# A change to a kernel

A Trainium2 kernel in raw Bass. Each change is traced through the code before it is run; then its result is given, and at the end why.

## The inputs

From the reference program:

~~~python
kernel_name = 'mk_adaln_d1_jaxref_r4_08cac4'
~~~

The reference program's inputs, by name, type and shape:

~~~text
L0_attn_X: float32 [2, 2048, 512]
L0_attn_S_n: float32 [2, 512]
L0_attn_W_Q: float32 [512, 512]
L0_attn_hh_b: float32 [512]
L0_attn_gn_weight: float32 [512]
L0_attn_gn_bias: float32 [512]
L0_ffn_lut: float32 [16]
L0_ffn_gate_idx: int32 [1376, 512]
L0_ffn_up_idx: int32 [1376, 512]
L0_ffn_down_idx: int32 [512, 1376]
L0_c: float32 [2, 512]
L0_wmod: float32 [512, 3072]
~~~

## The kernel

This version passes the check below. Parts that the changes do not touch are left out, as marked.

~~~python
from contextlib import ExitStack, contextmanager
import numpy as np
import concourse.bass as bass
from concourse import mybir
F32 = mybir.dt.float32
F16 = mybir.dt.float16
I32 = mybir.dt.int32
ALU = mybir.AluOpType
ACT = mybir.ActivationFunctionType
AX = mybir.AxisListType.X
RMAX = bass.bass_isa.ReduceOp.max
P = 128
BATCH, T, C = 2, 2048, 512
BLK = 512
A = BLK // P
K = C // P
NB = T // BLK
F = 1376
J = -(-F // P)
F_LAST = F - (J - 1) * P
GRP, GSZ = 32, 16
ROPE = 64
S = 2
G = BATCH * NB // S
LUT = 16
EPS = 1e-5
# ... lines 27 to 32 stand in the diff
        self.eng, self.sem, self.base, self.n = eng, sem, 0, 0
    def step(self, ins):
        ins.then_inc(self.sem, 1)
        self.n += 1
        self.eng.wait_ge(self.sem, self.base + self.n)
    @contextmanager
    def loop(self, first, end, per):
        start = self.base + self.n
        with self.eng.Fori(first, end) as i:
            self.base, self.n = start + (i - first) * per, 0
            yield i
            assert self.n == per, self.n
        self.base, self.n = start + (end - first) * per, 0
def reach(eng, sem, value):
    if not isinstance(value, int) or value > 0:
        eng.wait_ge(sem, value)
def build(nc, x, wq, hh_b, gn_w, gn_b, lut, idx, c_t, wmod, cos, sin, out):
    x2_dram = nc.dram_tensor("x2_dram", (BATCH, NB, P, A * C), F32, kind="Internal").ap()
    x_rows = x.rearrange("b (m p q) n -> b m p q n", p=P, q=A)
    x_toks = x.rearrange("b (m a p) n -> b m p a n", p=P, a=A)
    x2_rows = x2_dram.rearrange("b m p (q n) -> b m p q n", q=A)
    out_rows = out.rearrange("b (m p q) n -> b m p q n", p=P, q=A)
    with ExitStack() as ctx:
        def sb(name, shape, dt):
            return ctx.enter_context(nc.sbuf_tensor(name, shape, dt))
        def sem(name):
# ... lines 59 to 65 stand in the diff
        H = work[:, 0:A * C].rearrange("p (a n) -> p a n", a=A)
        hq_all = work[:, A * C:2 * A * C].bitcast(F16)
        hq = [hq_all[:, h * K * BLK:(h + 1) * K * BLK].rearrange("p (k n) -> p k n", k=K) for h in range(2)]
        R = [sb(f"R{i}", [P, A * C], F32) for i in range(2)]
        xa = sb("xa", [P, A, C], F32)
        h32 = sb("h32", [P, 2, BLK], F32)
        sq = sb("sq", [P, 2, BLK], F32)
        WQ = [sb(f"WQ{h}", [P, K, C], F16) for h in range(2)]
# ... lines 74 to 79 left out
        ident = sb("ident", [P, P], F32)
# ... lines 81 to 86 left out
        st = sb("st", [P, A, 6], F32)
        mv = sb("mv", [P, A, 2], F32)
        ls = sb("ls", [P, 5, A], F32)
        gs = sb("gs", [P, 4, A * GRP], F32)
        col = sb("col", [P, 16], F32)
        hd = sb("hd", [P, S, BLK], F32)
# ... lines 93 to 112 stand in the diff
        ln_stats = sem("ln_stats"); xn_ready = sem("xn_ready"); xt_ready = sem("xt_ready")
        h32_ready = sem("h32_ready"); hi_ready = sem("hi_ready"); lo_ready = sem("lo_ready")
# ... lines 115 to 121 stand in the diff
        block = ctx.enter_context(nc.Block())
        LN_A = [0, 1, 2, 3, 8, 9, 10, 11]
        LN_B = [4, 5, 6, 7, 12, 13, 14, 15]
        R_A = [0, 1, 2, 3, 6, 7, 8, 9]
# ... lines 126 to 135 stand in the diff
            def x2_of_block(b, q):
                return x2_dram.rearrange("b m p (q n) -> b q p m n", q=A)[b, q]
            sp.dma_start(cT[:], c_t).then_inc(const_in, 16)
            sp.dma_start(lutS[:], lut.partition_broadcast(P)).then_inc(const_in, 16)
            sp.dma_start(hhS[:], hh_b.partition_broadcast(P)).then_inc(const_in, 16)
            sp.dma_start(gnw[:], gn_w).then_inc(const_in, 16)
            sp.dma_start(gnb[:], gn_b).then_inc(const_in, 16)
            load_x(x_toks[0, 0], 0)
            wq_f32 = hid[0][:, 0:2 * K * C].bitcast(F32).rearrange("p (k n) -> p k n", k=K)
# ... lines 145 to 218 stand in the diff
            pool.wait_ge(id_zero, 1)
            nc.gpsimd.affine_select(out=ident[:], in_=ident[:], compare_op=ALU.not_equal, fill=1.0, base=0,
# ... lines 221 to 232 stand in the diff
                for k in range(K):
                    act.wait_ge(xt_ready, K * m + k + 1)
                    reach(act, lo_ready, K * m + max(k - 1, 0))
# ... lines 236 to 241 left out
                    nc.scalar.activation(dest[:, k], h32[:, k % 2], ACT.Copy).then_inc(hi_ready, 1)
            def tanh(n, a):
                act.wait_ge(pre_tanh, A * n + a + 1)
                nc.scalar.activation(H[:, a], H[:, a], ACT.Tanh, scale=c_isq).then_inc(tanh_ready, 1)
            def square(n, a):
                act.wait_ge(centered, A * n + a + 1)
                reach(act, sq_summed, A * n + max(a - 1, 0))
                nc.scalar.activation(sq[:, a % 2], H[:, a], ACT.Square).then_inc(squared, 1)
# ... lines 250 to 316 stand in the diff
            steps = Steps(dve, dstep)
            step = steps.step
            v = nc.vector
            def alone():
                v.memset(col[:, 15:16], 0.0)
            def rsqrt(x_, t_, y_):
                step(v.tensor_scalar(t_.bitcast(I32), x_.bitcast(I32), 1, None, ALU.logical_shift_right))
                step(v.tensor_scalar(y_.bitcast(I32), t_.bitcast(I32), -1.0, RSQRT_SEED, ALU.mult, ALU.add))
                for _ in range(3):
# ... lines 326 to 335 stand in the diff
                    ins = v.bn_aggr(mv[:, a], st[:, a])
                step(ins)
                reach(dve, xn_ready, m)
                step(v.tensor_scalar(ls[:, 0], mv[:, :, 1], EPS, None, ALU.add))
# ... lines 340 to 349 stand in the diff
                Q = bank(QY[a % 2])
                half = ROPE // 2
                at = (q * A + a) * half
# ... lines 353 to 374 left out
            def sum_squares(n, a):
                dve.wait_ge(squared, A * n + a + 1)
                v.tensor_reduce(gs[:, 1, a * GRP:(a + 1) * GRP], sq[:, a % 2].rearrange("p (g e) -> p g e", e=GSZ),
                                axis=AX, op=ALU.add).then_inc(sq_summed, 1)
            def group_scale(n, b):
                dve.wait_ge(sq_summed, A * n + A)
                step(v.tensor_scalar(gs[:, 1], gs[:, 1], 1.0 / GSZ, EPS, ALU.mult, ALU.add))
                rsqrt(gs[:, 1], gs[:, 2], gs[:, 3])
                r = gs[:, 3].rearrange("p (a g) -> p a g", a=A)
                ga = vec[:, GA, :, b].unsqueeze(2).broadcast_to((P, A, GRP))
                step(v.tensor_tensor(r, r, ga, ALU.mult))
# ... lines 386 to 397 stand in the diff
                    v.scalar_tensor_tensor(Rk, bank(TB[k % 2]), gnw[:, k:k + 1], Rk, ALU.mult, ALU.add) \
                     .then_inc(x2_ready, 1)
            def group_norm(n, q):
# ... lines 401 to 430 stand in the diff
            def hid_lo(g, j, s):
                u = (g * J + j) * S + s
                dve.wait_ge(hid_hi_ready, u + 1)
                at = bass.ds((j * S + s) * BLK, BLK)
                v.tensor_tensor(hid[1][:, at], hd[:, s], hid[0][:, at], ALU.subtract).then_inc(hid_ready, 1)
# ... lines 436 to 492 left out
                .then_inc(vec_ready, 1)
            for b in range(BATCH):
# ... lines 495 to 574 stand in the diff
                        reach(pe, h32_ready, K * m)
                        reach(pe, x2_ready, K * a_blocks)
                    else:
# ... lines 578 to 584 stand in the diff
                reach(pe, o_ready, y_before)
                for a in range(A):
                    reach(pe, q_taken, A * n + max(a - 1, 0))
                    for k in range(K):
                        for i, (wp, hp) in enumerate(SPLIT):
                            ins = nc.tensor.matmul(bank(QY[a % 2]), hq[hp][:, k, a * P:(a + 1) * P], WQ[wp][:, k],
                                                   start=(k == 0 and i == 0), stop=(k == K - 1 and i == 2))
                    ins.then_inc(q_ready, 1)
            def transpose_g(n, m):
                pe.wait_ge(g_ready, n + 1)
                pe.wait_ge(h32_ready, K * (m + 1))
                for k in range(K):
                    if k >= 2:
                        pe.wait_ge(x2_ready, K * n + k - 1)
                    for a in range(A):
                        ins = nc.tensor.transpose(bank(TB[k % 2])[:, a * P:(a + 1) * P],
                                                  H[:, a, k * P:(k + 1) * P], ident[:])
# ... lines 602 to 608 stand in the diff
                            at = (2 * j + t) * BLK + k * P
                            ins = nc.tensor.matmul(bank(GU[2 * s + t]), W[wp][:, bass.ds(at, P)], h2[hp][:, s, k],
                                                   start=(k == 0 and i == 0), stop=(k == K - 1 and i == 2))
                ins.then_inc(gu_ready, 1)
            def down(g, s, q, par):
# ... lines 614 to 621 left out
                ins.then_inc(y_ready, 1)
            def mod_vec(sections, slot):
                for s in sections:
                    pe.wait_ge(mod_in[s], 16)
# ... lines 626 to 632 stand in the diff
                pe.wait_ge(mod_in[s], 16)
# ... lines 634 to 698 stand in the diff
    angle = np.arange(T, dtype=np.float32)[:, None] * inv_freq[None, :]
    lay = lambda a: np.ascontiguousarray(
# ... lines 701 to 718 left out
~~~

## The check

Each version is built for the chip and then run in the instruction-level simulator with its race detector on. The run must end, and the outputs must be finite and agree with the reference within bounds. A version can fail by a data race, a semaphore race, a deadlock, NaN or inf, wrong values, a read of memory that it has not written, or a refusal by the build. The simulator fills memory that was never written with NaN and refuses most reads of bytes that still belong to an earlier tile. The race detector takes semaphore waits and drains, with what follows from them, as order. Queue order serves between TensorE's matmuls and transposes, except in the row-tile case below; on another engine it does not order a compute instruction's write after an earlier compute instruction's read, whatever the distance. It also counts as data races, when nothing orders them, two engines on one PSUM bank and 32-partition quadrant, reads included; two matmuls from different row tiles of one tiling mode into one bank and quadrant; and two Pool instructions in which different Q7 cores both read or both write the same 16 partitions, the cores being counted from each operand's start partition. A wait on an engine's compute instruction covers its earlier compute instructions. Most reads of SBUF or PSUM bytes last written under another tensor's name are refused, padding included.

## Change 1, to the kernel above

~~~diff
--- before.py
+++ after.py
@@ -27,6 +27,8 @@
 RSQRT_SEED = float(0x5F3759DF)
 EXP1 = float(1 << 23)
 SA, CA, GA, SB, CB, GB = range(6)
+NCH = 3 * J
+AHEAD = 4
 SPLIT = ((0, 0), (0, 1), (1, 0))
 class Steps:
     def __init__(self, eng, sem):
@@ -59,7 +61,9 @@
             return ctx.enter_context(nc.semaphore(name))
         w_all = sb("w_all", [P, 2 * 3 * J * BLK], F16)
         W = [w_all[:, h * 3 * J * BLK:(h + 1) * 3 * J * BLK] for h in range(2)]
-        mod_w = w_all[:, 0:2 * 6 * K * C].bitcast(F32).rearrange("p (s k n) -> p s k n", s=6, k=K)
+        MOD_AT = (0, 8, 16, 24, NCH + 16, NCH + 24)
+        mod_w = [w_all[:, at * BLK:at * BLK + 2 * K * C].bitcast(F32).rearrange("p (k n) -> p k n", k=K)
+                 for at in MOD_AT]
         hid = [sb(f"hid{h}", [P, J * S * BLK], F16) for h in range(2)]
         h2 = [sb(f"h2_{h}", [P, S, K, BLK], F16) for h in range(2)]
         work = sb("work", [P, 2 * A * C], F32)
@@ -93,20 +97,30 @@
         ps = ctx.enter_context(nc.psum_tensor("ps", [P, 8 * BLK], F32))
         def bank(i):
             return ps[:, i * BLK:(i + 1) * BLK]
-        GU, TB, QY, MASK = (0, 1, 2, 3), (4, 5), (6, 7), (4, 5, 6)
-        idxb = [h32[:, i, :].bitcast(I32) for i in range(2)]
-        bit = [sq[:, i, :].bitcast(I32) for i in range(2)]
-        pairs = [work[:, :].rearrange("p (g n) -> p g n", n=BLK)[:, g, :] for g in range(8)], \
-                [R[g // 4][:, g % 4 * BLK:(g % 4 + 1) * BLK] for g in range(8)]
+        GU, TB, QY = (0, 1, 2, 3), (4, 5), (6, 7)
+        h2_flat = [h.rearrange("p s k n -> p (s k n)").bitcast(F32) for h in h2]
+        def part(t, i):
+            return t[:, i * BLK:(i + 1) * BLK]
+        class Scratch:
+            def __init__(self, idx, bit, mask, pairs):
+                self.idx, self.bit = [i.bitcast(I32) for i in idx], [b.bitcast(I32) for b in bit]
+                self.mask, self.pairs = [m.bitcast(I32) for m in mask], pairs
+        in_attn = Scratch([part(h2_flat[0], i) for i in (0, 1)], [part(h2_flat[0], i) for i in (2, 3)],
+                          [part(h2_flat[1], i) for i in (0, 1, 2)],
+                          [[part(hid[i][:, :].bitcast(F32), g) for g in range(8)] for i in range(2)])
+        in_ffn = Scratch([h32[:, i] for i in range(2)], [sq[:, i] for i in range(2)], [xa[:, i] for i in range(3)],
+                         [[part(work, g) for g in range(8)], [part(R[g // 4], g % 4) for g in range(8)]])
+        def scratch(early):
+            return in_attn if early else in_ffn
         (c_wqmax, c_wqall, c_sq, c_isq, c_s, c_is, c_sh, c_kappa, c_kappa2, c_e, c_tmp) = \
             (col[:, i:i + 1] for i in range(11))
-        x_in = sem("x_in"); rows_in = [sem("rows_in0"), sem("rows_in1")]
+        x_in = sem("x_in"); x_in_h = sem("x_in_h"); rows_in = [sem("rows_in0"), sem("rows_in1")]
         wq_in = sem("wq_in"); const_in = sem("const_in"); rope_in = sem("rope_in")
         mod_in = [sem(f"mod_in{s}") for s in range(6)]
         idx_in = [sem("idx_in0"), sem("idx_in1")]
         x2_out = sem("x2_out"); y_out = sem("y_out")
         id_zero = sem("id_zero"); id_ready = sem("id_ready"); wq_all = sem("wq_all")
-        dstep = sem("dstep"); astep = sem("astep")
+        dstep = sem("dstep")
         silu_c = sem("silu_c"); vec_mm = sem("vec_mm"); row_mm = sem("row_mm")
         vec_ready = sem("vec_ready"); row_ready = sem("row_ready")
         wq_max = sem("wq_max"); wq_ready = sem("wq_ready"); scales_ready = sem("scales_ready")
@@ -115,7 +129,7 @@
         q_ready = sem("q_ready"); q_taken = sem("q_taken"); pre_tanh = sem("pre_tanh"); tanh_ready = sem("tanh_ready")
         centered = sem("centered"); squared = sem("squared"); sq_summed = sem("sq_summed")
         g_ready = sem("g_ready"); gt_ready = sem("gt_ready"); x2_ready = sem("x2_ready")
-        bit_ready = sem("bit_ready"); pairs_ready = sem("pairs_ready"); w_built = sem("w_built")
+        idx_used = sem("idx_used"); bit_ready = sem("bit_ready"); w_hi = sem("w_hi"); pairs_ready = sem("pairs_ready"); w_built = sem("w_built")
         gu_ready = sem("gu_ready"); silu_ready = sem("silu_ready"); hd_ready = sem("hd_ready")
         hid_hi_ready = sem("hid_hi_ready"); hid_ready = sem("hid_ready")
         y_ready = sem("y_ready"); o_ready = sem("o_ready")
@@ -126,10 +140,14 @@
         R_D = [4, 5, 10, 11, 12, 13, 14, 15]
         @block.sync
         def _(sp):
-            def load_x(src, m):
-                reach(sp, xt_ready, 4 * m)
-                sp.dma_start(xa[:], src).then_inc(x_in, 16)
-            def load_rows(r, src, count):
+            def load_x(src, m, tile=xa):
+                reach(sp, xt_ready, K * m if tile is xa else 0)
+                sp.dma_start(tile[:], src).then_inc(x_in if tile is xa else x_in_h, 16)
+            def load_idx(w, par, early):
+                reach(sp, idx_used, w - 1)
+                sp.dma_start(scratch(early).idx[par], idx[w] if isinstance(w, int) else
+                             idx[bass.ds(w, 1)].squeeze(0)).then_inc(idx_in[par], 16)
+            def load_rows(r, src):
                 sp.dma_start(R[r].rearrange("p (q n) -> p q n", q=A), src).then_inc(rows_in[r], 16)
             def rows_of_block(b, q):
                 return x.rearrange("b (m p q) n -> b q p m n", p=P, q=A)[b, q]
@@ -145,74 +163,85 @@
             sp.dma_start(wq_f32, wq.rearrange("(k p) n -> p k n", p=P)).then_inc(wq_in, 16)
             mod_v = wmod.rearrange("(k p) (s n) -> s p k n", p=P, s=6)
             for s in (SA, CA, GA):
-                sp.dma_start(mod_w[:, s], mod_v[s]).then_inc(mod_in[s], 16)
+                sp.dma_start(mod_w[s], mod_v[s]).then_inc(mod_in[s], 16)
             sp.dma_start(cosT[:], cos).then_inc(rope_in, 16)
             sp.dma_start(sinT[:], sin).then_inc(rope_in, 16)
-            load_rows(0, rows_of_block(0, 0), 0)
+            load_rows(0, rows_of_block(0, 0))
             for s in (SB, CB, GB):
-                sp.dma_start(mod_w[:, s], mod_v[s]).then_inc(mod_in[s], 16)
+                sp.dma_start(mod_w[s], mod_v[s]).then_inc(mod_in[s], 16)
+            load_idx(0, 0, True)
+            load_idx(1, 1, True)
             for q in range(NB):
-                n = q
                 if q + 1 < NB:
-                    load_x(x_toks[0, q + 1], LN_A[n] + 1)
-                    reach(sp, x2_out, 16 * n)
-                    load_rows((n + 1) % 2, rows_of_block(0, q + 1), 0)
-                sp.wait_ge(x2_ready, K * (n + 1))
-                if n:
-                    sp.wait_ge(x2_out, 16 * n)
-                sp.dma_start(x2_of_block(0, q), R[n % 2].rearrange("p (q n) -> p q n", q=A)).then_inc(x2_out, 16)
+                    load_x(x_toks[0, q + 1], q + 1)
+                    reach(sp, x2_out, 16 * q)
+                    load_rows((q + 1) % 2, rows_of_block(0, q + 1))
+                for i in range(2, AHEAD + 2):
+                    if i == AHEAD + 1:
+                        sp.wait_ge(x2_ready, K * (q + 1))
+                        sp.dma_start(x2_of_block(0, q), R[q % 2].rearrange("p (q n) -> p q n", q=A)) \
+                          .then_inc(x2_out, 16)
+                    w = AHEAD * q + i
+                    if w < AHEAD * NB:
+                        load_idx(w, w % 2, True)
             sp.wait_ge(x2_out, 16 * NB)
-            for s in range(S + 1):
-                load_x(x2_rows[0, s], LN_B[s])
-            for w in range(2):
-                if w == 0:
-                    sp.wait_ge(lo_ready, K * (LN_B[S - 1] + 1))
-                sp.dma_start(idxb[w], idx[w]).then_inc(idx_in[w], 16)
-            with sp.Fori(1, (3 * J + 1) // 2) as i:
-                for w in range(2):
-                    sp.wait_ge(w_built, 2 * i + w - 1)
-                    sp.dma_start(idxb[w], idx[bass.ds(2 * i + w, 1)].squeeze(0)).then_inc(idx_in[w], 16)
+            load_x(x2_rows[0, 0], LN_B[0])
+            load_x(x2_rows[0, 1], LN_B[1], H)
+            sp.wait_ge(lo_ready, K * (LN_B[1] + 1))
+            for w in (AHEAD * NB, AHEAD * NB + 1):
+                load_idx(w, w % 2, False)
+            with sp.Fori(AHEAD * NB // 2 + 1, NCH // 2) as i:
+                for par in range(2):
+                    load_idx(2 * i + par, par, False)
+            load_idx(NCH - 1, 0, False)
             def load_ffn_block(blk):
                 load_x(x2_rows[blk // NB, blk % NB], LN_B[blk])
+            def out_rows_of(g, s, first):
+                blk = g * S + s
+                with sp.Fori(first, first + A // 2) as q:
+                    sp.wait_ge(o_ready, blk * A + q + 1)
+                    sp.dma_start(out_rows[blk // NB, blk % NB, :, bass.ds(q, 1), :].squeeze(1),
+                                 R[R_D[blk] % 2][:, bass.ds(q * C, C)]).then_inc(y_out, 16)
             def down_io(g):
-                b = g * S // NB
-                if g + 1 < G:
-                    load_ffn_block((g + 1) * S + 1)
                 for s in range(S):
-                    r = R_D[g * S + s]
-                    m = (g * S + s) % NB
-                    with sp.Fori(0, A) as q:
-                        d = (g * S + s) * A + q
-                        sp.wait_ge(o_ready, d + 1)
-                        sp.dma_start(out_rows[b, m, :, bass.ds(q, 1), :].squeeze(1),
-                                     R[r % 2][:, bass.ds(q * C, C)]).then_inc(y_out, 16)
-                    sp.wait_ge(y_out, 16 * (g * S + s + 1) * A)
+                    out_rows_of(g, s, 0)
+                    if g + 1 < G and s == 0:
+                        load_ffn_block((g + 1) * S + 1)
+                    if g == 0 and s == 1:
+                        load_x(x_toks[1, 0], LN_A[NB])
+                    if g == 1 and s == 1:
+                        load_ffn_block(3 * S)
+                    out_rows_of(g, s, A // 2)
             def load_down_rows(g, s):
-                b = g * S // NB
-                load_rows(R_D[g * S + s] % 2, x2_rows[b, (g * S + s) % NB], 0)
+                blk = g * S + s
+                if g >= 2:
+                    sp.wait_ge(y_out, 16 * A * (blk - 1))
+                load_rows(R_D[blk] % 2, x2_rows[blk // NB, blk % NB])
             for g in range(G):
+                if g == 0:
+                    sp.wait_ge(w_built, NCH)
+                    load_ffn_block(S)
                 if g == 1:
                     for q in range(NB):
                         n = NB + q
                         if q == 0:
-                            load_x(x_toks[1, 0], LN_A[n])
-                            load_rows(R_A[n] % 2, rows_of_block(1, 0), 0)
+                            sp.wait_ge(y_out, 16 * A * (S - 1))
+                            load_rows(R_A[n] % 2, rows_of_block(1, 0))
                         if q + 1 < NB:
                             load_x(x_toks[1, q + 1], LN_A[n] + 1)
+                            if q == 0:
+                                sp.wait_ge(y_out, 16 * A * S)
                             reach(sp, x2_out, 16 * n)
-                            load_rows(R_A[n + 1] % 2, rows_of_block(1, q + 1), 0)
+                            load_rows(R_A[n + 1] % 2, rows_of_block(1, q + 1))
                         sp.wait_ge(x2_ready, K * (n + 1))
-                        sp.wait_ge(x2_out, 16 * n)
-                        sp.dma_start(x2_of_block(1, q), R[R_A[n] % 2].rearrange("p (q n) -> p q n", q=A)).then_inc(x2_out, 16)
+                        sp.dma_start(x2_of_block(1, q), R[R_A[n] % 2].rearrange("p (q n) -> p q n", q=A)) \
+                          .then_inc(x2_out, 16)
                     sp.wait_ge(x2_out, 16 * BATCH * NB)
                     load_ffn_block(2 * S)
-                if g == 2:
-                    load_ffn_block(3 * S)
-                if g == 0:
-                    sp.wait_ge(w_built, 3 * J)
                 for s in range(S):
                     load_down_rows(g, s)
                 down_io(g)
+            sp.wait_ge(y_out, 16 * A * BATCH * NB)
         @block.gpsimd
         def _(pool):
             nc.gpsimd.memset(ident[:], 0.0).then_inc(id_zero, 1)
@@ -221,12 +250,42 @@
                                     pattern=[[-1, P]], channel_multiplier=1).then_inc(id_ready, 1)
             pool.wait_ge(wq_max, 1)
             nc.gpsimd.partition_all_reduce(c_wqall, c_wqmax, P, RMAX).then_inc(wq_all, 1)
+            def split_lo(m, hi, lo):
+                for k in range(K):
+                    pool.wait_ge(hi_ready, K * m + k + 1)
+                    nc.gpsimd.tensor_tensor(lo[:, k], h32[:, k % 2], hi[:, k], ALU.subtract).then_inc(lo_ready, 1)
+            def table_lo(w, par, early):
+                pool.wait_ge(w_hi, w + 1)
+                hi, lo = (W[h][:, bass.ds(w * BLK, BLK)] for h in range(2))
+                nc.gpsimd.tensor_tensor(lo, scratch(early).pairs[par][0], hi, ALU.subtract).then_inc(w_built, 1)
+            split_lo(0, hq[0], hq[1])
+            with pool.Fori(0, NB - 1) as q:
+                table_lo(AHEAD * q, 0, True)
+                split_lo(q + 1, hq[0], hq[1])
+                for i in range(1, AHEAD):
+                    table_lo(AHEAD * q + i, i % 2, True)
+            for w in range(AHEAD * (NB - 1), AHEAD * NB):
+                table_lo(w, w % 2, True)
+            for s in range(S):
+                split_lo(LN_B[s], h2[0][:, s], h2[1][:, s])
+            with pool.Fori(AHEAD * NB // 2, NCH // 2) as i:
+                for par in range(2):
+                    table_lo(2 * i + par, par, False)
+            table_lo(NCH - 1, 0, False)
+            for g in range(G):
+                if g == 1:
+                    split_lo(LN_A[NB], hq[0], hq[1])
+                    with pool.Fori(LN_A[NB] + 1, LN_A[2 * NB - 1] + 1) as m:
+                        split_lo(m, hq[0], hq[1])
+                if g + 1 < G:
+                    for s in range(S):
+                        split_lo(LN_B[(g + 1) * S + s], h2[0][:, s], h2[1][:, s])
         @block.scalar
         def _(act):
-            def norm(m):
+            def norm(m, x_=xa):
                 act.wait_ge(ln_stats, m + 1)
                 for a in range(A):
-                    ins = nc.scalar.activation(xa[:, a], xa[:, a], ACT.Identity,
+                    ins = nc.scalar.activation(x_[:, a], x_[:, a], ACT.Identity,
                                                bias=ls[:, 3, a:a + 1], scale=ls[:, 2, a:a + 1])
                 ins.then_inc(xn_ready, 1)
             def affine(m, scale, shift, b, dest, dest_free):
@@ -250,67 +309,94 @@
             def silu(g, j, s):
                 u = (g * J + j) * S + s
                 act.wait_ge(gu_ready, u + 1)
-                reach(act, hd_ready, u - 1 if g or s else u)
+                reach(act, hd_ready, u - 1)
                 nc.scalar.activation(sg[:, s], bank(GU[2 * s]), ACT.Silu, scale=c_is).then_inc(silu_ready, 1)
             def hid_hi(g, j, s):
                 u = (g * J + j) * S + s
                 act.wait_ge(hd_ready, u + 1)
                 nc.scalar.activation(hid[0][:, bass.ds((j * S + s) * BLK, BLK)], hd[:, s], ACT.Copy) \
                   .then_inc(hid_hi_ready, 1)
-            def pair_tables(w, par):
+            def pair_tables(w, par, early):
                 act.wait_ge(bit_ready, w + 1)
                 reach(act, w_built, w - 1)
+                s_ = scratch(early)
                 for g in range(8):
-                    ins = nc.scalar.activation(pairs[par][g], bit[par], ACT.Identity,
+                    ins = nc.scalar.activation(s_.pairs[par][g], s_.bit[par], ACT.Identity,
                                                bias=lutS[:, 2 * g:2 * g + 1], scale=lutD[:, g:g + 1])
                 ins.then_inc(pairs_ready, 1)
+            def tanh_squares(n):
+                tanh(n, 0); tanh(n, 1); square(n, 0); tanh(n, 2)
+                square(n, 1); tanh(n, 3); square(n, 2); square(n, 3)
             act.wait_ge(const_in, 80)
             nc.scalar.activation(cT[:], cT[:], ACT.Silu).then_inc(silu_c, 1)
             act.wait_ge(vec_ready, 1)
-            with act.Fori(0, NB) as q:
-                norm(q)
-                affine(q, CA, SA, 0, hq[0], lambda: act.wait_ge(q_ready, A * q))
-                tanh(q, 0); tanh(q, 1); square(q, 0); tanh(q, 2)
-                square(q, 1); tanh(q, 3); square(q, 2); square(q, 3)
+            norm(0)
+            affine(0, CA, SA, 0, hq[0], lambda: None)
+            pair_tables(0, 0, True)
+            with act.Fori(0, NB - 1) as q:
+                norm(q + 1)
+                pair_tables(AHEAD * q + 1, 1, True)
+                tanh_squares(q)
+                affine(q + 1, CA, SA, 0, hq[0], lambda: act.wait_ge(q_ready, A * q + A))
+                for i in range(2, AHEAD + 1):
+                    pair_tables(AHEAD * q + i, i % 2, True)
+            w = AHEAD * (NB - 1)
+            pair_tables(w + 1, 1, True)
+            tanh_squares(NB - 1)
+            for i in range(2, AHEAD):
+                pair_tables(w + i, i % 2, True)
             act.wait_ge(vec_ready, 2)
+            act.wait_ge(w_built, AHEAD * NB)
             for s in range(S):
-                norm(LN_B[s])
+                norm(LN_B[s], H if s else xa)
                 affine(LN_B[s], CB, SB, 0, h2[0][:, s], lambda: None)
-            norm(LN_B[S])
-            for w in range(3):
-                pair_tables(w, w % 2)
-            with act.Fori(0, (J - 1) // 2) as it:
-                for jj in range(2):
-                    for t in range(3):
-                        w = 3 + 3 * jj + t
-                        pair_tables(6 * it + w, w % 2)
-                    j = 2 * it + jj
-                    silu(0, j, 0); silu(0, j, 1); hid_hi(0, j, 0); hid_hi(0, j, 1)
-            silu(0, J - 1, 0); silu(0, J - 1, 1); hid_hi(0, J - 1, 0); hid_hi(0, J - 1, 1)
+            first = AHEAD * NB
+            pair_tables(first, 0, False)
+            def tables_units(j):
+                for s in range(S):
+                    silu(0, j, s)
+                    pair_tables(first + 2 * j + s + 1, (s + 1) % 2, False)
+                    hid_hi(0, j, s)
+            tables_units(0)
+            with act.Fori(1, (NCH - 1 - first) // 2) as j:
+                tables_units(j)
+            with act.Fori((NCH - 1 - first) // 2, J) as j:
+                for s in range(S):
+                    silu(0, j, s)
+                    hid_hi(0, j, s)
+            def gate_units(g, first, end):
+                with act.Fori(first, end) as j:
+                    for s in range(S):
+                        silu(g, j, s)
+                        hid_hi(g, j, s)
             for g in range(G):
                 if g == 1:
-                    with act.Fori(0, NB) as q:
+                    norm(LN_A[NB])
+                    gate_units(g, 0, 1)
+                    affine(LN_A[NB], CA, SA, 1, hq[0], lambda: None)
+                    gate_units(g, 1, 2)
+                    def attn_unit(q, i):
+                        j = 2 + 2 * q + i // S
+                        silu(g, j, i % S)
+                        hid_hi(g, j, i % S)
+                    with act.Fori(0, NB - 1) as q:
                         n, m = NB + q, LN_A[NB] + q
-                        norm(m)
-                        silu(g, 2 * q, 0); hid_hi(g, 2 * q, 0)
-                        affine(m, CA, SA, 1, hq[0], lambda: act.wait_ge(q_ready, A * n))
-                        silu(g, 2 * q, 1); hid_hi(g, 2 * q, 1)
-                        tanh(n, 0); tanh(n, 1); square(n, 0); tanh(n, 2)
-                        square(n, 1); tanh(n, 3); square(n, 2); square(n, 3)
-                        silu(g, 2 * q + 1, 0); hid_hi(g, 2 * q + 1, 0)
-                        silu(g, 2 * q + 1, 1); hid_hi(g, 2 * q + 1, 1)
-                if g > 0:
-                    if g + 1 < G:
-                        norm(LN_B[(g + 1) * S])
-                    with act.Fori(2 * NB if g == 1 else 0, J) as j:
-                        for s in range(S):
-                            silu(g, j, s)
-                            hid_hi(g, j, s)
+                        norm(m + 1)
+                        tanh_squares(n)
+                        attn_unit(q, 0)
+                        affine(m + 1, CA, SA, 1, hq[0], lambda: act.wait_ge(q_ready, A * n + A))
+                        for i in range(1, 2 * S):
+                            attn_unit(q, i)
+                    tanh_squares(2 * NB - 1)
+                    for i in range(2 * S):
+                        attn_unit(NB - 1, i)
+                    gate_units(g, 2 + 2 * NB, J)
+                if g > 1:
+                    gate_units(g, 0, J)
                 if g + 1 < G:
                     for s in range(S):
                         blk = (g + 1) * S + s
-                        if s:
-                            norm(LN_B[blk])
+                        norm(LN_B[blk])
                         affine(LN_B[blk], CB, SB, blk // NB, h2[0][:, s], lambda: None)
         @block.vector
         def _(dve):
@@ -326,10 +412,14 @@
                     step(v.tensor_tensor(t_, y_, y_, ALU.mult))
                     step(v.scalar_tensor_tensor(t_, t_, -0.5, x_, ALU.mult, ALU.mult))
                     step(v.scalar_tensor_tensor(y_, t_, 1.5, y_, ALU.add, ALU.mult))
-            def stats(m):
-                dve.wait_ge(x_in, 16 * m + 16)
+            def stats(m, x_=xa):
+                if x_ is xa:
+                    late = not isinstance(m, int) or m > LN_B[1]
+                    dve.wait_ge(x_in, 16 * m + (0 if late else 16))
+                else:
+                    dve.wait_ge(x_in_h, 16)
                 for a in range(A):
-                    ins = v.bn_stats(st[:, a], xa[:, a])
+                    ins = v.bn_stats(st[:, a], x_[:, a])
                 step(ins)
                 alone()
                 for a in range(A):
@@ -340,10 +430,6 @@
                 rsqrt(ls[:, 0], ls[:, 1], ls[:, 2])
                 v.scalar_tensor_tensor(ls[:, 3], mv[:, :, 0], -1.0, ls[:, 2], ALU.mult, ALU.mult) \
                  .then_inc(ln_stats, 1)
-            def split_lo(m, hi, lo):
-                for k in range(K):
-                    dve.wait_ge(hi_ready, K * m + k + 1)
-                    v.tensor_tensor(lo[:, k], h32[:, k % 2], hi[:, k], ALU.subtract).then_inc(lo_ready, 1)
             def rope_relu(n, q, a):
                 reach(dve, pre_tanh, A * n + a)
                 dve.wait_ge(q_ready, A * n + a + 1)
@@ -386,12 +472,13 @@
                 Hg = H.rearrange("p a (g e) -> p (a g) e", e=GSZ)
                 v.tensor_tensor(Hg, Hg, gs[:, 3].unsqueeze(2).broadcast_to((P, A * GRP, GSZ)), ALU.mult) \
                  .then_inc(g_ready, 1)
-            def residual(n, b, r, loads):
+            def rows_ready(n, b, r, loads):
                 dve.wait_ge(rows_in[r], 16 * loads)
                 for k in range(K):
                     Rk = R[r][:, k * C:(k + 1) * C]
                     ins = v.scalar_tensor_tensor(Rk, gaB[:, b], gnb[:, k:k + 1], Rk, ALU.mult, ALU.add)
                 step(ins)
+            def residual(n, r):
                 for k in range(K):
                     Rk = R[r][:, k * C:(k + 1) * C]
                     dve.wait_ge(gt_ready, K * n + k + 1)
@@ -401,30 +488,29 @@
                 rope_relu(n, q, 0); rope_relu(n, q, 1); center(n, 0); rope_relu(n, q, 2)
                 center(n, 1); sum_squares(n, 0); rope_relu(n, q, 3); center(n, 2)
                 sum_squares(n, 1); center(n, 3); sum_squares(n, 2); sum_squares(n, 3)
-            def low_bit(w, par, count):
-                dve.wait_ge(idx_in[par], 16 * count)
-                v.tensor_scalar(bit[par], idxb[par], 1, None, ALU.bitwise_and).then_inc(bit_ready, 1)
-            def build_chunk(w, par, slot, nxt):
+            def low_bit(w, par, early):
+                dve.wait_ge(idx_in[par], 16 * ((w - par) // 2 + 1) if isinstance(w, int) else 8 * (w - par) + 16)
+                s_ = scratch(early)
+                v.tensor_scalar(s_.bit[par], s_.idx[par], 1, None, ALU.bitwise_and).then_inc(bit_ready, 1)
+            def build_chunk(w, par, early, more=True):
+                s_ = scratch(early)
                 for i in range(3):
-                    ins = v.tensor_scalar(bank(MASK[i]).bitcast(I32), idxb[par], 2 << i, None, ALU.bitwise_and)
-                if nxt is not None:
-                    step(ins)
-                    low_bit(*nxt)
-                else:
-                    step(ins)
+                    ins = v.tensor_scalar(s_.mask[i], s_.idx[par], 2 << i, None, ALU.bitwise_and)
+                ins.then_inc(idx_used, 1)
+                if more:
+                    low_bit(w + 1, 1 - par, early)
+                dve.wait_ge(idx_used, w + 1)
                 dve.wait_ge(pairs_ready, w + 1)
-                g = pairs[par]
+                g = s_.pairs[par]
                 for level, span in ((0, 1), (1, 2), (2, 4)):
                     alone()
                     for at in range(0, 8, 2 * span):
-                        ins = v.copy_predicated(g[at], bank(MASK[level]).bitcast(I32), g[at + span])
+                        ins = v.copy_predicated(g[at], s_.mask[level], g[at + span])
                     step(ins)
-                hi, lo = (W[h][:, bass.ds(slot * BLK, BLK)] for h in range(2))
-                step(v.tensor_scalar(hi, g[0], 1.0, None, ALU.mult))
-                v.tensor_tensor(lo, g[0], hi, ALU.subtract).then_inc(w_built, 1)
+                v.tensor_scalar(W[0][:, bass.ds(w * BLK, BLK)], g[0], 1.0, None, ALU.mult).then_inc(w_hi, 1)
             def hidden(g, j, s):
                 u = (g * J + j) * S + s
-                reach(dve, hid_ready, u - 1 if g or s else u)
+                reach(dve, hid_ready, u - 1)
                 dve.wait_ge(silu_ready, u + 1)
                 v.scalar_tensor_tensor(hd[:, s], bank(GU[2 * s + 1]), c_kappa, sg[:, s], ALU.mult, ALU.mult) \
                  .then_inc(hd_ready, 1)
@@ -495,80 +581,95 @@
                 dve.wait_ge(row_mm, b + 1)
                 step(gate_of(gaB[:, b], bank(GU[b]), hd[:, 0], hd[:, 1]))
             dve.wait_ge(rope_in, 32)
-            stats_steps, per_rope, per_center = 14, 2, 2
-            per_a = 14 + 4 * 2 + 4 * 2 + 13 + 1
-            with steps.loop(0, NB // 2, 2 * per_a) as it:
-                for half in range(2):
-                    q = 2 * it + half
-                    split_lo(q, hq[0], hq[1])
-                    group_norm(q, q)
-                    group_scale(q, 0)
-                    residual(q, 0, half, it + 1)
+            low_bit(0, 0, True)
+            def attn_block(q, half, last):
+                w = AHEAD * q
+                if not last:
                     stats(q + 1)
+                build_chunk(w, 0, True)
+                group_norm(q, q)
+                group_scale(q, 0)
+                build_chunk(w + 1, 1, True)
+                rows_ready(q, 0, half, (q - half) // 2 + 1)
+                residual(q, half)
+                for i in range(2, AHEAD):
+                    build_chunk(w + i, i % 2, True, not last or i + 1 < AHEAD)
+            attn_block(0, 0, False)
+            attn_block(1, 1, False)
+            attn_block(2, 0, False)
+            attn_block(3, 1, True)
             dve.wait_ge(vec_mm, 2)
             v.tensor_copy(vec[:, SB], vps[:, SB])
             v.tensor_scalar(vec[:, CB], vps[:, CB], 1.0, None, ALU.add).then_inc(vec_ready, 1)
             for b in range(BATCH):
                 dve.wait_ge(row_mm, BATCH + b + 1)
                 step(gate_of(gbB[:, b], bank(GU[2 + b]), hd[:, 0], hd[:, 1]))
-            split_lo(LN_B[0], h2[0][:, 0], h2[1][:, 0])
-            stats(LN_B[1])
-            split_lo(LN_B[1], h2[0][:, 1], h2[1][:, 1])
-            stats(LN_B[S])
-            def slot_of(j, t):
-                return 2 * j + t if t < 2 else 2 * J + j
-            low_bit(0, 0, 1)
-            for w in range(3):
-                build_chunk(w, w % 2, slot_of(0, w), (w + 1, (w + 1) % 2, (w + 1) // 2 + 1))
-            with steps.loop(0, (J - 1) // 2, 6 * 5) as it:
-                for jj in range(2):
-                    for t in range(3):
-                        w = 3 + 3 * jj + t
-                        build_chunk(6 * it + w, w % 2, slot_of(2 * it + 1 + jj, t),
-                                    (6 * it + w + 1, (w + 1) % 2, 3 * it + (w + 1) // 2 + 1))
-                    j = 2 * it + jj
-                    hidden(0, j, 0); hidden(0, j, 1); hid_lo(0, j, 0); hid_lo(0, j, 1)
+            stats(LN_B[0])
+            stats(LN_B[1], H)
+            first = AHEAD * NB
+            low_bit(first, 0, False)
+            def tables_unit(j, s, lo):
+                build_chunk(first + 2 * j + s, s % 2, False)
+                hidden(0, j, s)
+                if lo:
+                    hid_lo(0, j - (1 - s), 1 - s)
+            tables_unit(0, 0, False)
+            tables_unit(0, 1, True)
+            with steps.loop(1, (NCH - 1 - first) // 2, 6) as j:
+                for s in range(S):
+                    tables_unit(j, s, True)
+            build_chunk(NCH - 1, 0, False, False)
+            with steps.loop((NCH - 1 - first) // 2, J, 0) as j:
+                for s in range(S):
+                    hidden(0, j, s)
+                    hid_lo(0, j - (1 - s), 1 - s)
+            hid_lo(0, J - 1, 1)
+            dve.wait_ge(w_built, NCH)
             for h in range(2):
-                ins = v.memset(W[h][F_LAST:P, (3 * J - 1) * BLK:], 0.0)
+                ins = v.memset(W[h][F_LAST:P, (NCH - 1) * BLK:], 0.0)
             ins.then_inc(w_built, 1)
-            hidden(0, J - 1, 0); hidden(0, J - 1, 1); hid_lo(0, J - 1, 0); hid_lo(0, J - 1, 1)
+            def gate_units(g, first, end):
+                with steps.loop(first, end, 0) as j:
+                    for s in range(S):
+                        hidden(g, j, s)
+                        hid_lo(g, j, s)
             for g in range(G):
                 b = g * S // NB
                 if g == 1:
                     stats(LN_A[NB])
-                    with steps.loop(0, NB // 2, 2 * (4 * 2 + 4 * 2 + 13 + 1 + 14)) as it:
-                        for half in range(2):
-                            q = 2 * it + half
-                            n, m = NB + q, LN_A[NB] + q
-                            hidden(g, 2 * q, 0); hid_lo(g, 2 * q, 0)
-                            split_lo(m, hq[0], hq[1])
-                            hidden(g, 2 * q, 1); hid_lo(g, 2 * q, 1)
-                            group_norm(n, q)
-                            hidden(g, 2 * q + 1, 0); hid_lo(g, 2 * q + 1, 0)
-                            group_scale(n, 1)
-                            hidden(g, 2 * q + 1, 1); hid_lo(g, 2 * q + 1, 1)
-                            residual(n, 1, half, 3 + it + 1)
+                    gate_units(g, 0, 2)
+                    def attn_unit(q, i):
+                        j = 2 + 2 * q + i // S
+                        hidden(g, j, i % S)
+                        hid_lo(g, j, i % S)
+                    def attn_block(q, half, last):
+                        n, m = NB + q, LN_A[NB] + q
+                        if not last:
                             stats(m + 1)
-                if g > 0:
-                    if g == 2:
-                        stats(LN_B[(g + 1) * S])
-                    with steps.loop(2 * NB if g == 1 else 0, J, 0) as j:
-                        for s in range(S):
-                            hidden(g, j, s)
-                            hid_lo(g, j, s)
+                        group_norm(n, q)
+                        attn_unit(q, 0)
+                        group_scale(n, 1)
+                        rows_ready(n, 1, half, (R_A[NB] + q - half) // 2 + 1)
+                        attn_unit(q, 1)
+                        residual(n, half)
+                        attn_unit(q, 2)
+                        attn_unit(q, 3)
+                    for q in range(NB):
+                        attn_block(q, q % 2, q == NB - 1)
+                    gate_units(g, 2 + 2 * NB, J)
+                if g > 1:
+                    gate_units(g, 0, J)
                 for s in range(S):
                     blk, nxt = g * S + s, (g + 1) * S + s
                     if g + 1 < G:
-                        split_lo(LN_B[nxt], h2[0][:, s], h2[1][:, s])
-                        if s + 1 < S:
-                            stats(LN_B[nxt + 1])
+                        stats(LN_B[nxt])
                     dve.wait_ge(rows_in[R_D[blk] % 2], 16 * (R_D[blk] // 2 + 1))
                     with steps.loop(0, A // 2, 2) as i:
                         for par in range(2):
                             down_out(g, s, 2 * i + par, b, par)
         @block.tensor
         def _(pe):
-            def transpose_x(m, a_blocks):
+            def transpose_x(m, a_blocks, x_=xa):
                 pe.wait_ge(xn_ready, m + 1)
                 for k in range(K):
                     if k < 2:
@@ -578,7 +679,7 @@
                         pe.wait_ge(h32_ready, K * m + k - 1)
                     for a in range(A):
                         ins = nc.tensor.transpose(bank(TB[k % 2])[:, a * P:(a + 1) * P],
-                                                  xa[:, a, k * P:(k + 1) * P], ident[:])
+                                                  x_[:, a, k * P:(k + 1) * P], ident[:])
                     ins.then_inc(xt_ready, 1)
             def project(n, m, y_before):
                 pe.wait_ge(lo_ready, K * (m + 1))
@@ -602,7 +703,7 @@
                     ins.then_inc(gt_ready, 1)
             def gate_up(g, j, s):
                 u = (g * J + j) * S + s
-                reach(pe, hd_ready, u - 1 if g or s else u)
+                reach(pe, hd_ready, u - 1)
                 for t in range(2):
                     for k in range(K):
                         for i, (wp, hp) in enumerate(SPLIT):
@@ -626,7 +727,7 @@
                     for kb in range(K):
                         at = (slot(s) * K + kb) * BATCH
                         for k in range(K):
-                            ins = nc.tensor.matmul(bank(QY[1])[:, at:at + BATCH], mod_w[:, s, k, kb * P:(kb + 1) * P],
+                            ins = nc.tensor.matmul(bank(QY[1])[:, at:at + BATCH], mod_w[s][:, k, kb * P:(kb + 1) * P],
                                                    cT[:, k], start=k == 0, stop=k == K - 1)
                 ins.then_inc(vec_mm, 1)
             def mod_row(s, first):
@@ -634,65 +735,81 @@
                 for b in range(BATCH):
                     for k in range(K):
                         ins = nc.tensor.matmul(bank(GU[first + b]), cT[:, k, b:b + 1].broadcast_to((P, P)),
-                                               mod_w[:, s, k], start=k == 0, stop=k == K - 1)
+                                               mod_w[s][:, k], start=k == 0, stop=k == K - 1)
                     ins.then_inc(row_mm, 1)
             pe.wait_ge(silu_c, 1)
             pe.wait_ge(id_ready, 1)
             mod_vec((SA, CA, GA), lambda s: s)
             mod_row(GA, 0)
             pe.wait_ge(wq_ready, 1)
-            with pe.Fori(0, NB) as q:
-                transpose_x(q, q)
+            transpose_x(0, 0)
+            with pe.Fori(0, NB - 1) as q:
                 project(q, q, 0)
-                transpose_g(q, q)
+                transpose_x(q + 1, q)
+                transpose_g(q, q + 1)
+            project(NB - 1, NB - 1, 0)
+            transpose_g(NB - 1, NB - 1)
             pe.wait_ge(q_taken, A * NB)
             mod_vec((SB, CB), lambda s: s)
             mod_row(GB, 2)
             pe.wait_ge(vec_ready, 2)
             transpose_x(LN_B[0], NB)
-            transpose_x(LN_B[1], NB)
             for g in range(G):
                 if g == 0:
-                    pe.wait_ge(lo_ready, K * (LN_B[1] + 1))
-                    with pe.Fori(0, J) as j:
-                        pe.wait_ge(w_built, 3 * j + 2)
+                    for s in range(S):
+                        if s:
+                            transpose_x(LN_B[s], NB, H)
+                        pe.wait_ge(lo_ready, K * (LN_B[s] + 1))
+                        gate_up(g, 0, s)
+                    with pe.Fori(1, J) as j:
+                        pe.wait_ge(w_built, 2 * j + 2)
                         for s in range(S):
                             gate_up(g, j, s)
-                    pe.wait_ge(w_built, 3 * J + 1)
+                    pe.wait_ge(w_built, NCH + 1)
+                else:
+                    pe.wait_ge(lo_ready, K * (LN_B[S * g + 1] + 1))
                 if g == 1:
-                    pe.wait_ge(lo_ready, K * (LN_B[S * g + 1] + 1))
-                    with pe.Fori(0, NB) as q:
+                    for s in range(S):
+                        gate_up(g, 0, s)
+                    transpose_x(LN_A[NB], NB)
+                    for s in range(S):
+                        gate_up(g, 1, s)
+                    def attn_block(q, last):
                         n, m = NB + q, LN_A[NB] + q
-                        gate_up(g, 2 * q, 0)
-                        transpose_x(m, n)
-                        gate_up(g, 2 * q, 1)
                         project(n, m, A * S * g)
-                        gate_up(g, 2 * q + 1, 0)
-                        gate_up(g, 2 * q + 1, 1)
-                        transpose_g(n, m)
-                if g > 0:
-                    pe.wait_ge(lo_ready, K * (LN_B[S * g + 1] + 1))
-                    with pe.Fori(2 * NB if g == 1 else 0, J) as j:
+                        gate_up(g, 2 + 2 * q, 0)
+                        if not last:
+                            transpose_x(m + 1, n)
+                        gate_up(g, 2 + 2 * q, 1)
+                        gate_up(g, 3 + 2 * q, 0)
+                        transpose_g(n, m if last else m + 1)
+                        gate_up(g, 3 + 2 * q, 1)
+                    with pe.Fori(0, NB - 1) as q:
+                        attn_block(q, False)
+                    attn_block(NB - 1, True)
+                    for s in range(S):
+                        gate_up(g, J - 1, s)
+                if g > 1:
+                    with pe.Fori(0, J) as j:
                         for s in range(S):
                             gate_up(g, j, s)
                 pe.wait_ge(hid_ready, (g + 1) * J * S)
                 for s in range(S):
-                    nxt = (g + 1) * S + s
+                    down(g, s, 0, 0)
+                    down(g, s, 1, 1)
                     if g + 1 < G:
-                        transpose_x(LN_B[nxt], NB if g < 1 else 2 * NB)
-                    with pe.Fori(0, A // 2) as i:
-                        down(g, s, 2 * i, 0)
-                        down(g, s, 2 * i + 1, 1)
+                        transpose_x(LN_B[(g + 1) * S + s], NB if g < 1 else 2 * NB)
+                    down(g, s, 2, 0)
+                    down(g, s, 3, 1)
 _INS = {"x": "L0_attn_X", "wq": "L0_attn_W_Q", "hh_b": "L0_attn_hh_b", "lut": "L0_ffn_lut", "wmod": "L0_wmod"}
 def chunks(gate_idx, up_idx, down_idx):
     def padded(a):
         return np.concatenate([a, np.zeros((J * P - F,) + a.shape[1:], a.dtype)])
     def by_channel(a):
         return padded(a).reshape(J, P, K, P).transpose(0, 3, 2, 1)
-    down = padded(np.ascontiguousarray(down_idx.T)).reshape(J, P, K, P)
-    parts = [by_channel(gate_idx), by_channel(up_idx), down]
-    order = np.stack([a.reshape(J, P, BLK) for a in parts], axis=1).reshape(3 * J, P, BLK)
-    return np.concatenate([order, np.zeros((1, P, BLK), order.dtype)])
+    down = padded(np.ascontiguousarray(down_idx.T)).reshape(J, P, K * P)
+    gate_up = np.stack([by_channel(gate_idx), by_channel(up_idx)], axis=1).reshape(2 * J, P, BLK)
+    return np.concatenate([gate_up, down])
 def rope_tables():
     e = (np.arange(0, ROPE, 2, dtype=np.float32) / np.float32(ROPE)).astype(np.float64)
     inv_freq = (1 / (np.float64(10000) ** e).astype(np.float32)).astype(np.float32)
~~~

### Trace

1. Hunks in order.
- Constants NCH = 33 and AHEAD = 4.
- `mod_w` becomes six views of `w_all` at `MOD_AT`.
- `Scratch` sets: early ones on `h2` and `hid`, later ones on `h32`, `sq`, `xa`, `work`, `R`. Masks leave PSUM.
- Semaphores `x_in_h`, `idx_used` and `w_hi` are added; `astep` goes.
- SP: `load_idx`, reordered loads, `out_rows_of`, partial waits on `y_out`.
- Pool takes over `split_lo` and the table low halves.
- ACT and DVE: 16 chunks built during attention, 17 during the first FFN group.
- PE: `transpose_x` runs one block ahead.
- Host: chunk order is gate/up pairs, then down.

2. Does `MOD_AT` collide with early tables? The slots are 0-7, 8-15, 16-23, 24-31, 49-56 and 57-64 of 66. Early chunks 0..15 write high slots 0-15 (over SA, CA) and low slots 33-48 (free). SA and CA are last read by the first `mod_vec`, which increments `vec_mm`; vec is built from that before the DVE reaches `low_bit(0, 0, True)`. Chunks 16 and up come after `dve.wait_ge(row_mm, BATCH + b + 1)`, so GB, CB and SB have been read. No overlap in time.

3. Who owns the early scratch? An `h2` half holds 4096 f16 = 2048 f32, four parts of 512; at most four are used. A `hid` half holds 5632 f32, and pairs need 4096. `hid[0]` also held `wq_f32`. ACT writes pairs only after `bit_ready` 1, a DVE increment that covers earlier DVE work; any wq reader in the left-out lines is not judged. Before `h2` and `hid` return to their normal use, ACT runs `act.wait_ge(w_built, AHEAD * NB)` = 16, and Pool's 16th increment follows `w_hi`, thus all mask, idx and pair reads. Closed.

4. Chunk handshake, w = 0, 1, 2. `load_idx(2)` reaches `idx_used` 1, set after chunk 0's masks, which follow `low_bit(0)`. `low_bit(w + 1)` overwrites `bit[1 - par]`, last read by ACT for w-1; the DVE waited `pairs_ready` w in the previous chunk. ACT rewrites `pairs[par]` after `reach(act, w_built, w - 1)`, so Pool's read of chunk w-2 is over. The `idx_in` target for w = 16 is 16*9 = 144, after eight even loads; for w = 32 it is 8*32+16 = 272, the 17th. Each parity has its own semaphore with one load in flight. Counts agree.

5. Could SP and the DVE block each other? At q = 0 SP loads x 1, rows 1, idx 2, 3, 4, then waits `x2_ready` 4 before idx 5. The DVE needs idx 4 in chunk 3 and idx 5 only in chunk 4, after `residual(0)`. At q = 3, idx 14 and 15 are the last early ones. No cycle there.

6. FFN scratch. `load_idx(16)` follows `lo_ready` 24, which follows Pool's last read of `h32` and the PE transposes of `xa` and `H`. The DVE's mask writes into `xa` and ACT's pair writes into `work` and `R` follow that DMA. The chunk loop covers j = 1..7: w = 18..31, then 32 alone, 3 steps each, 6 per trip, as declared. ACT's last `pair_tables` is 16+2*7+2 = 32. Closed.

7. `x_in` counts. Block 5 goes into `H` under `x_in_h`, so from m = 6 on the total is 16*m: m = 6 gives 96, after five loads to 80 and one more. Loads run 6, 7, 8, 9..11, 12, 13, 14, 15, each after `xt_ready` K*m. Correct, and each waits for its predecessor's consumer.

8. Pool: `tensor_tensor` on SBUF operands only, all from partition 0. It cannot meet PSUM. The new `work` and `hq` uses in group 1 follow `dve.wait_ge(w_built, NCH)` through `stats(LN_A[NB])` and `ln_stats`. PE order in `transpose_x(q + 1, q)` then `transpose_g(q, q + 1)` shares TB under `x2_ready` K*q and `h32_ready` K*(q+2). Fine.

9. Rows in `R`. R0 receives loads numbered 0, 2, 4, 6, 8 and so on. `rows_ready` wants (6+q-half)//2+1 = 4, 4, 5, 5. These agree. `x2_out`: stores 2 and 3 may now be in flight together, but the next wait is for the full 64, so it asks for every one issued.

10. `y_out`: does each wait ask for everything issued? The removed line `sp.wait_ge(y_out, 16 * (g * S + s + 1) * A)` did, after each block's four stores. Now `down_io(0)` issues four stores for block 0 (from R0) and four for block 1 (from R1) with no `y_out` wait between them, 128 increments in all. Then at g = 1, q = 0 comes `sp.wait_ge(y_out, 16 * A * (S - 1))`, that is 64, followed by `load_rows(R_A[n] % 2, ...)`, R_A[4] = 6, into R0.

11. Do block 0's stores necessarily supply those 64? All eight are on the SP queue. The Trainium skill's page "DMA: Bandwidth & Descriptors" says completion is not FIFO per issuing engine, and that two DMAs in flight sharing a semaphore can pass an intermediate threshold with the later one's increments. The `o_ready` waits before each store order its issue, not the completion of the previous one. Thus block 1's increments can meet the wait for 64 while a block 0 store still reads R0.

12. Is the pattern repeated? At g = 2, `sp.wait_ge(y_out, 16 * A * (blk - 1))` with blk = 4 asks for 192 with 256 issued; blk = 5 asks for 256, all issued. At g = 3, blk = 6 asks for 320 with 384 issued. Only the waits for 128, 256 and the total are full. Elsewhere the kernel keeps concurrent loads on separate semaphores (`rows_in0/1`, `idx_in0/1`, `mod_in`) or waits for their full total.

13. Weighing. Buffers, counts and progress otherwise hold, and arithmetic looks unchanged, so wrong values, hang and build refusal are unlikely. The partial `y_out` wait is present on every schedule, first at g = 1, a wait that increments of different unordered DMAs can meet. The forecast is a semaphore race, with some chance that the checker takes stores from one queue as completing in order.

Verdict before the run: it fails with a semaphore race (chance of passing: 36 in 100).

### Result

The version failed with a semaphore race.

~~~text
SemaphoreRace: SP (I-239) waits for semaphore $116 y_out >= 64, which can be met by SP (I-191) (incremented it to 48), SP (I-191) (incremented it to 64) and also by SP (I-235) (incremented it to 112), SP (I-235) (incremented it to 128): on hardware the wait may pass after either.
~~~

## Trying a fix

Steps 10 to 12 found it. The wait y_out >= 64 at SP (I-239) is the one before the reload of R0. Block 0's stores, SP (I-191), take $116 to 48 and 64, but block 1's, SP (I-235), whose increments are reported at 112 and 128, can meet it too.

~~~diff
--- before.py
+++ after.py
@@ -119,5 +119,5 @@
         mod_in = [sem(f"mod_in{s}") for s in range(6)]
         idx_in = [sem("idx_in0"), sem("idx_in1")]
-        x2_out = sem("x2_out"); y_out = sem("y_out")
+        x2_out = sem("x2_out"); y_out = [sem("y_out0"), sem("y_out1")]
         id_zero = sem("id_zero"); id_ready = sem("id_ready"); wq_all = sem("wq_all")
         dstep = sem("dstep")
@@ -202,5 +202,5 @@
                     sp.wait_ge(o_ready, blk * A + q + 1)
                     sp.dma_start(out_rows[blk // NB, blk % NB, :, bass.ds(q, 1), :].squeeze(1),
-                                 R[R_D[blk] % 2][:, bass.ds(q * C, C)]).then_inc(y_out, 16)
+                                 R[R_D[blk] % 2][:, bass.ds(q * C, C)]).then_inc(y_out[R_D[blk] % 2], 16)
             def down_io(g):
                 for s in range(S):
@@ -216,5 +216,5 @@
                 blk = g * S + s
                 if g >= 2:
-                    sp.wait_ge(y_out, 16 * A * (blk - 1))
+                    sp.wait_ge(y_out[R_D[blk] % 2], 16 * A * (blk // 2))
                 load_rows(R_D[blk] % 2, x2_rows[blk // NB, blk % NB])
             for g in range(G):
@@ -226,10 +226,10 @@
                         n = NB + q
                         if q == 0:
-                            sp.wait_ge(y_out, 16 * A * (S - 1))
+                            sp.wait_ge(y_out[R_A[n] % 2], 16 * A)
                             load_rows(R_A[n] % 2, rows_of_block(1, 0))
                         if q + 1 < NB:
                             load_x(x_toks[1, q + 1], LN_A[n] + 1)
                             if q == 0:
-                                sp.wait_ge(y_out, 16 * A * S)
+                                sp.wait_ge(y_out[R_A[n + 1] % 2], 16 * A)
                             reach(sp, x2_out, 16 * n)
                             load_rows(R_A[n + 1] % 2, rows_of_block(1, q + 1))
@@ -242,5 +242,6 @@
                     load_down_rows(g, s)
                 down_io(g)
-            sp.wait_ge(y_out, 16 * A * BATCH * NB)
+            for r in range(2):
+                sp.wait_ge(y_out[r], 16 * A * BATCH * NB // 2)
         @block.gpsimd
         def _(pool):
~~~

Each half of R now has its own store semaphore. Every reload waits for all stores issued from that half: 64 at group 1, then 128 and 192, and 256 for each at the end. Later stores follow those waits on SP, so none can fill a count early. One more semaphore is needed, and a left-out user of y_out would break. The larger risk is a fault after group 1 begins that this race hid; the recounted waits there show none. Chance of passing: 80 in 100.

The patched version passed the check.

The run confirms that the split counts close the race and that no second fault shows in the check; the patched version was not run on a chip. The patch cures the fault. At each partial wait of the change it asks for all that its buffer's semaphore has been given, and stores of the other buffer may stay in flight. It costs one more semaphore and gives up no overlap. A left-out user of `y_out` was only a guessed risk.

## Why change 1 failed

A wait on a shared DMA semaphore proves which transfers landed when every increment that it does not count is ordered after the wait, or after the increments that it does count. Block 1's stores were ordered after neither, so here the wait had to ask for everything issued on the semaphore by then. The Trainium skill's DMA page gives the reason: completion is not FIFO per issuing engine. Before the change, the wait for `16 * (g * S + s + 1) * A` after each block's four stores asked for the full count. On a chip the wait could pass while a block 0 store still reads `R[0]`.

The trace in hindsight. The forecast before the run was right. Steps 10 and 11 decided it. Step 12's values recount correctly: 192 of 256 at blk 4, 256 of 256 at blk 5, 320 of 384 at blk 6. The patched version has none of these partial waits.

Step 9's words "the next wait is for the full 64, so it asks for every one issued" hold, since four stores give 64. Step 12 is false in "Only the waits for 128, 256 and the total are full": the wait at blk 7 asks for 384 with 384 issued, so it is full too. The forecast does not rest on that.

Step 3 left the readers of `wq_f32` to unprinted lines. The result settles step 13's doubt whether the checker takes stores from one queue as completing in order: for this wait on their shared semaphore it does not.

To carry over. When a change removes per-block waits on a DMA semaphore, compare each remaining wait's value with the total issued on that semaphore by then; a smaller value does not identify which transfers landed, unless the increments left out of the count are ordered after the wait or after the counted ones.
